# Two-layer pre-activation convolution block (box/spectral convolution, then 10x10-tile spectral convolution) on raw engines with hand-placed semaphores

A Trainium2 kernel in raw Bass, reviewed for correctness before it was run.

## The reference

~~~python
import numpy as np
import jax
import jax.numpy as jnp
def _softmax(x, axis=-1):
    return jax.nn.softmax(x, axis=axis)
def _gelu(x):
    return jax.nn.gelu(x, approximate=True)
def _silu(x):
    return jax.nn.silu(x)
def _sigmoid(x):
    return jax.nn.sigmoid(x)
def _layernorm(x, axis=-1, eps=1e-5):
    m = jnp.mean(x, axis=axis, keepdims=True)
    v = jnp.var(x, axis=axis, keepdims=True)
    return (x - m) / jnp.sqrt(v + eps)
def _scatter_add(tgt, idx, src, axis=0):
    return tgt.at[idx].add(src)
def _segment_sum(src, seg, n):
    return jax.ops.segment_sum(src, seg, n)
kernel_name = 'mk_conv_preact_d2_conv_nchw64_a7d649'
def setup_inputs(seed: int = 0):
    np.random.seed(seed)
    _w = jnp.asarray
    def _rec_inputs():
        import jax
        import jax.numpy as jnp
        _gk = jax.random.key(seed)
        x = -0.0003929 + 0.9999 * jax.random.normal(jax.random.fold_in(_gk, 1), (16, 64, 128, 128), jnp.float32)
        return x
    x = _rec_inputs()
    def _L0_conv_setup():
        import jax, jax.numpy as jnp
        from jax import lax
        import numpy as np
        TRUNC = 16
        key = jax.random.key(seed)
        k1, k2, k3 = jax.random.split(key, 3)
        B, C_in, C_out, H, W, K = (16, 64, 64, 128, 128, 3)
        x = jax.random.normal(k1, (B, C_in, H, W), dtype=jnp.float32)
        conv_w = 0.05 * jax.random.normal(k2, (C_out, C_in, K), dtype=jnp.float32)
        conv_b = 0.05 * jax.random.normal(k3, (C_out,), dtype=jnp.float32)
        bias = jnp.zeros((1,), dtype=jnp.float32)
        return {'x': x, 'conv_w': conv_w, 'conv_b': conv_b, 'bias': bias}
    _L0_conv_all = _L0_conv_setup()
    _L0_conv_in = {k: v for k, v in _L0_conv_all.items() if k in ('conv_w', 'conv_b', 'bias', )}
    del _L0_conv_all
    def _L1_conv_setup():
        import math
        import jax, jax.numpy as jnp
        import numpy as np
        M_TILE = 8
        R_K = 3
        N = M_TILE + R_K - 1
        PAD = 1
        SCALE_BITS = 20
        def _rot_mats(n, inverse):
            sign = 1.0 if inverse else -1.0
            k = np.arange(n)[:, None]
            i = np.arange(n)[None, :]
            ang = sign * 2.0 * np.pi * k * i / n
            ang = (ang + np.pi) % (2.0 * np.pi) - np.pi
            neg = np.zeros((n, n), dtype=bool)
            hi = ang > np.pi / 2
            ang = np.where(hi, ang - np.pi, ang)
            neg |= hi
            lo = ang < -np.pi / 2
            ang = np.where(lo, ang + np.pi, ang)
            neg |= lo
            S = float(2 ** SCALE_BITS)
            lam = np.round(-np.tan(ang / 2.0) * S) / S
            gam = np.round(np.sin(ang) * S) / S
            s = np.where(neg, -1.0, 1.0)
            Mrr = s * (1.0 + lam * gam)
            Mri = s * (2.0 * lam + gam * lam * lam)
            Mir = s * gam
            Mii = s * (1.0 + gam * lam)
            f32 = lambda a: jnp.asarray(a, dtype=jnp.float32)
            return (f32(Mrr), f32(Mri), f32(Mir), f32(Mii))
        FWD_MATS = _rot_mats(N, inverse=False)
        INV_MATS = _rot_mats(N, inverse=True)
        def _t1d(xre, xim, mats, scale):
            Mrr, Mri, Mir, Mii = mats
            if xim is None:
                ore = xre @ Mrr.T
                oim = xre @ Mir.T
            else:
                ore = xre @ Mrr.T + xim @ Mri.T
                oim = xre @ Mir.T + xim @ Mii.T
            if scale != 1.0:
                ore = ore * scale
                oim = oim * scale
            return (ore, oim)
        def _t2d(xre, xim, mats, scale):
            re, im = _t1d(xre, xim, mats, scale)
            re = jnp.swapaxes(re, -1, -2)
            im = jnp.swapaxes(im, -1, -2)
            re, im = _t1d(re, im, mats, scale)
            return (jnp.swapaxes(re, -1, -2), jnp.swapaxes(im, -1, -2))
        def _forward(x, weight_re, weight_im):
            B, C, H, W = x.shape
            O = weight_re.shape[0]
            xp = jnp.pad(x, ((0, 0), (0, 0), (PAD, PAD), (PAD, PAD)))
            Hp, Wp = (H + 2 * PAD, W + 2 * PAD)
            th = max(1, math.ceil((Hp - N) / M_TILE) + 1)
            tw = max(1, math.ceil((Wp - N) / M_TILE) + 1)
            Hq = (th - 1) * M_TILE + N
            Wq = (tw - 1) * M_TILE + N
            if Hq > Hp or Wq > Wp:
                xp = jnp.pad(xp, ((0, 0), (0, 0), (0, Hq - Hp), (0, Wq - Wp)))
            r_idx = (np.arange(th) * M_TILE)[:, None] + np.arange(N)
            c_idx = (np.arange(tw) * M_TILE)[:, None] + np.arange(N)
            tiles = xp[:, :, r_idx[:, None, :, None], c_idx[None, :, None, :]]
            L = th * tw
            tiles = tiles.transpose(0, 2, 3, 1, 4, 5).reshape(B, L, C, N, N)
            Xre, Xim = _t2d(tiles, None, FWD_MATS, 1.0)
            Yre = jnp.einsum('blixy,oixy->bloxy', Xre, weight_re) - jnp.einsum('blixy,oixy->bloxy', Xim, weight_im)
            Yim = jnp.einsum('blixy,oixy->bloxy', Xre, weight_im) + jnp.einsum('blixy,oixy->bloxy', Xim, weight_re)
            ore, _ = _t2d(Yre, Yim, INV_MATS, 1.0 / N)
            start = (R_K - 1) // 2
            out = ore[..., start:start + M_TILE, start:start + M_TILE]
            out = out.reshape(B, th, tw, O, M_TILE, M_TILE)
            out = out.transpose(0, 3, 1, 4, 2, 5).reshape(B, O, th * M_TILE, tw * M_TILE)
            return out[:, :, :H, :W]
        key = jax.random.key(seed)
        k1, k2, k3 = jax.random.split(key, 3)
        B, C, O, H, W = (8, 64, 64, 224, 224)
        x = jax.random.normal(k1, (B, C, H, W), dtype=jnp.float32)
        weight_re = jax.random.normal(k2, (O, C, N, N), dtype=jnp.float32)
        weight_im = jax.random.normal(k3, (O, C, N, N), dtype=jnp.float32)
        return {'x': x, 'weight_re': weight_re, 'weight_im': weight_im}
    _L1_conv_all = _L1_conv_setup()
    _L1_conv_in = {k: v for k, v in _L1_conv_all.items() if k in ('weight_re', 'weight_im', )}
    del _L1_conv_all
    return {
        "x": x,
        "L0_conv_conv_w": _L0_conv_in["conv_w"],
        "L0_conv_conv_b": _L0_conv_in["conv_b"],
        "L0_conv_bias": _L0_conv_in["bias"],
        "L1_conv_weight_re": _L1_conv_in["weight_re"],
        "L1_conv_weight_im": _L1_conv_in["weight_im"],
    }
def reference(x, L0_conv_conv_w, L0_conv_conv_b, L0_conv_bias, L1_conv_weight_re, L1_conv_weight_im):
    import jax
    import jax.numpy as jnp
    def _L0_conv_ref(x, conv_w, conv_b, bias):
        import jax, jax.numpy as jnp
        from jax import lax
        import numpy as np
        TRUNC = 16
        B, C, H, W = x.shape
        K = conv_w.shape[-1]
        w2d = jnp.broadcast_to(conv_w[..., None], conv_w.shape + (K,))
        pad = K // 2
        conv_out = lax.conv_general_dilated(x, w2d, window_strides=(1, 1), padding=[(pad, pad), (pad, pad)], dimension_numbers=('NCHW', 'OIHW', 'NCHW'))
        conv_out = conv_out + conv_b[None, :, None, None]
        x_fft = jnp.fft.fftn(x, axes=(2, 3))[..., :TRUNC, :TRUNC]
        w_pad = jnp.pad(w2d, ((0, 0), (0, 0), (0, H - K), (0, W - K)))
        k_fft = jnp.fft.fftn(w_pad, axes=(2, 3))[..., :TRUNC, :TRUNC]
        out_fft = jnp.einsum('bcxy,kcxy->bkxy', x_fft, k_fft)
        out = jnp.fft.ifftn(out_fft, s=(H, W), axes=(2, 3)).real
        return out + conv_out + bias
    def _L1_conv_ref(x, weight_re, weight_im):
        import math
        import jax, jax.numpy as jnp
        import numpy as np
        M_TILE = 8
        R_K = 3
        N = M_TILE + R_K - 1
        PAD = 1
        SCALE_BITS = 20
        def _rot_mats(n, inverse):
            sign = 1.0 if inverse else -1.0
            k = np.arange(n)[:, None]
            i = np.arange(n)[None, :]
            ang = sign * 2.0 * np.pi * k * i / n
            ang = (ang + np.pi) % (2.0 * np.pi) - np.pi
            neg = np.zeros((n, n), dtype=bool)
            hi = ang > np.pi / 2
            ang = np.where(hi, ang - np.pi, ang)
            neg |= hi
            lo = ang < -np.pi / 2
            ang = np.where(lo, ang + np.pi, ang)
            neg |= lo
            S = float(2 ** SCALE_BITS)
            lam = np.round(-np.tan(ang / 2.0) * S) / S
            gam = np.round(np.sin(ang) * S) / S
            s = np.where(neg, -1.0, 1.0)
            Mrr = s * (1.0 + lam * gam)
            Mri = s * (2.0 * lam + gam * lam * lam)
            Mir = s * gam
            Mii = s * (1.0 + gam * lam)
            f32 = lambda a: jnp.asarray(a, dtype=jnp.float32)
            return (f32(Mrr), f32(Mri), f32(Mir), f32(Mii))
        FWD_MATS = _rot_mats(N, inverse=False)
        INV_MATS = _rot_mats(N, inverse=True)
        def _t1d(xre, xim, mats, scale):
            Mrr, Mri, Mir, Mii = mats
            if xim is None:
                ore = xre @ Mrr.T
                oim = xre @ Mir.T
            else:
                ore = xre @ Mrr.T + xim @ Mri.T
                oim = xre @ Mir.T + xim @ Mii.T
            if scale != 1.0:
                ore = ore * scale
                oim = oim * scale
            return (ore, oim)
        def _t2d(xre, xim, mats, scale):
            re, im = _t1d(xre, xim, mats, scale)
            re = jnp.swapaxes(re, -1, -2)
            im = jnp.swapaxes(im, -1, -2)
            re, im = _t1d(re, im, mats, scale)
            return (jnp.swapaxes(re, -1, -2), jnp.swapaxes(im, -1, -2))
        def _forward(x, weight_re, weight_im):
            B, C, H, W = x.shape
            O = weight_re.shape[0]
            xp = jnp.pad(x, ((0, 0), (0, 0), (PAD, PAD), (PAD, PAD)))
            Hp, Wp = (H + 2 * PAD, W + 2 * PAD)
            th = max(1, math.ceil((Hp - N) / M_TILE) + 1)
            tw = max(1, math.ceil((Wp - N) / M_TILE) + 1)
            Hq = (th - 1) * M_TILE + N
            Wq = (tw - 1) * M_TILE + N
            if Hq > Hp or Wq > Wp:
                xp = jnp.pad(xp, ((0, 0), (0, 0), (0, Hq - Hp), (0, Wq - Wp)))
            r_idx = (np.arange(th) * M_TILE)[:, None] + np.arange(N)
            c_idx = (np.arange(tw) * M_TILE)[:, None] + np.arange(N)
            tiles = xp[:, :, r_idx[:, None, :, None], c_idx[None, :, None, :]]
            L = th * tw
            tiles = tiles.transpose(0, 2, 3, 1, 4, 5).reshape(B, L, C, N, N)
            Xre, Xim = _t2d(tiles, None, FWD_MATS, 1.0)
            Yre = jnp.einsum('blixy,oixy->bloxy', Xre, weight_re) - jnp.einsum('blixy,oixy->bloxy', Xim, weight_im)
            Yim = jnp.einsum('blixy,oixy->bloxy', Xre, weight_im) + jnp.einsum('blixy,oixy->bloxy', Xim, weight_re)
            ore, _ = _t2d(Yre, Yim, INV_MATS, 1.0 / N)
            start = (R_K - 1) // 2
            out = ore[..., start:start + M_TILE, start:start + M_TILE]
            out = out.reshape(B, th, tw, O, M_TILE, M_TILE)
            out = out.transpose(0, 3, 1, 4, 2, 5).reshape(B, O, th * M_TILE, tw * M_TILE)
            return out[:, :, :H, :W]
        return _forward(x, weight_re, weight_im)
    def _gn(v, G=32, eps=1e-5):
        B_, C_, H_, W_ = v.shape
        g = v.reshape(B_, G, C_ // G, H_, W_)
        m = jnp.mean(g, axis=(2, 3, 4), keepdims=True)
        s = jnp.var(g, axis=(2, 3, 4), keepdims=True)
        return ((g - m) / jnp.sqrt(s + eps)).reshape(v.shape)
    def _ln_c(v, eps=1e-6):
        m = jnp.mean(v, axis=1, keepdims=True)
        s = jnp.var(v, axis=1, keepdims=True)
        return (v - m) / jnp.sqrt(s + eps)
    def _ln_t(v, eps=1e-5):
        m = jnp.mean(v, axis=-1, keepdims=True)
        s = jnp.var(v, axis=-1, keepdims=True)
        return (v - m) / jnp.sqrt(s + eps)
    def _to_tokens(v):
        B_, C_, H_, W_ = v.shape
        return v.reshape(B_, C_, H_ * W_).transpose(0, 2, 1)
    def _from_tokens(t, like):
        B_, C_, H_, W_ = like.shape
        return t.transpose(0, 2, 1).reshape(B_, C_, H_, W_)
    x = x + _L0_conv_ref(_gn(x), L0_conv_conv_w, L0_conv_conv_b, L0_conv_bias)
    x = x + _L1_conv_ref(_gn(x), L1_conv_weight_re, L1_conv_weight_im)
    return x
_drawn_inputs = setup_inputs
def setup_inputs(seed=0):
    import zlib
    import numpy as np
    out = dict(_drawn_inputs(seed))
    spreads = {}
    factors = {'L0_conv_conv_b': 2.822}
    for name, (base, spread) in spreads.items():
        noise = np.random.default_rng([zlib.crc32(name.encode()), seed]).standard_normal(out[name].shape)
        drawn = base * np.exp(spread * noise) if base else spread * noise
        out[name] = jnp.asarray(drawn.astype(out[name].dtype))
    for name, factor in factors.items():
        out[name] = (out[name] * factor).astype(out[name].dtype)
    return out
~~~

## The kernel

A first version; none has passed the check yet.

The kernel runs both residual layers for each image without leaving SBUF. Layer 0 is a group norm, a 3-tap row convolution over a width box sum, and a 16x16 truncated-spectrum term added into the same PSUM group through a split-fp16 matmul. Layer 1 is a second group norm followed by 10x10 tile transforms, 50 packed real-frequency products and a cropped inverse added onto the residual. Five engine programs loop over eight trips of two images, with large SBUF regions shared between phases and most hand-overs counted on a semaphore as `it * (U * per_image) + ...`.

~~~python
import math
import numpy as np
import concourse.bass as bass
from concourse import mybir
from contextlib import ExitStack
C, H, W = 64, 128, 128
P = 128
GROUPS = 32
EPS = 1e-5
K0 = 3
TRUNC = 16
M_TILE, N_FREQ = 8, 10
TILES = H // M_TILE
PX = N_FREQ * N_FREQ
SLOTS = PX // 2
HALF = H // 2
ROWPAIRS = H // 2
BLOCKS = ROWPAIRS + 1
GCHUNK = 4
GCHUNKS = -(-BLOCKS // GCHUNK)
CONV_FILLS = ROWPAIRS // 4
PAIRS = TILES * TILES // 2
GRP = 2
T1_FILLS = PAIRS // GRP // 4
FW_FILLS = T1_FILLS // 2
FQ_FILLS = -(-SLOTS // 4)
T2_FILLS = C // 4
IN_FILLS = PAIRS // GRP // 8
INV_N = 96
def transform_matrices(inverse):
    n, sign = N_FREQ, 1.0 if inverse else -1.0
    k = np.arange(n)[:, None]
    i = np.arange(n)[None, :]
    ang = sign * 2.0 * np.pi * k * i / n
    ang = (ang + np.pi) % (2.0 * np.pi) - np.pi
    neg = np.zeros((n, n), dtype=bool)
    hi = ang > np.pi / 2
    ang = np.where(hi, ang - np.pi, ang)
    neg |= hi
    lo = ang < -np.pi / 2
    ang = np.where(lo, ang + np.pi, ang)
    neg |= lo
    size = float(2 ** 20)
    lam = np.round(-np.tan(ang / 2.0) * size) / size
    gam = np.round(np.sin(ang) * size) / size
    s = np.where(neg, -1.0, 1.0)
    out = (s * (1.0 + lam * gam), s * (2.0 * lam + gam * lam * lam), s * gam, s * (1.0 + gam * lam))
    return [m.astype(np.float32).astype(np.float64) for m in out]
def frequency_slots():
    slots, seen = [], set()
    for a in range(N_FREQ):
        for b in range(N_FREQ):
            partner = ((-a) % N_FREQ, (-b) % N_FREQ)
            if (a, b) != partner and partner not in seen:
                seen.add((a, b))
                slots.append(((a, b), (a, b), True))
    h = N_FREQ // 2
    slots.append(((0, 0), (0, h), False))
    slots.append(((h, 0), (h, h), False))
    return slots
def constants():
    f32 = np.float32
    out = {}
    out["ident"] = np.eye(P, dtype=f32)
    out["ident16"] = np.eye(P, dtype=np.float16)
    grp = (np.arange(P) % C) // (C // GROUPS)
    out["gmean"] = (grp[:, None] == grp[None, :]).astype(f32) / (2 * C // GROUPS)
    rr, ri, ir, ii = transform_matrices(False)
    re = np.einsum("bj,ai->ijab", rr, rr) + np.einsum("bj,ai->ijab", ir, ri)
    im = np.einsum("bj,ai->ijab", rr, ir) + np.einsum("bj,ai->ijab", ir, ii)
    fwd = np.zeros((P, 2, SLOTS))
    slots = frequency_slots()
    for n, (k, l, cplx) in enumerate(slots):
        fwd[:PX, 0, n] = re[:, :, k[0], k[1]].reshape(-1)
        fwd[:PX, 1, n] = (im if cplx else re)[:, :, l[0], l[1]].reshape(-1)
    out["fwd"] = fwd.reshape(P, PX).astype(f32)
    rr, ri, ir, ii = transform_matrices(True)
    sc = 1.0 / N_FREQ ** 2
    are = (np.einsum("jb,ia->abij", rr, rr) + np.einsum("jb,ia->abij", ir, ri)) * sc
    aim = (np.einsum("jb,ia->abij", ri, rr) + np.einsum("jb,ia->abij", ii, ri)) * sc
    inv = np.zeros((P, INV_N))
    for n, (k, l, cplx) in enumerate(slots):
        a = are[k[0], k[1], 1:1 + M_TILE, 1:1 + M_TILE].reshape(-1)
        b = (aim if cplx else are)[l[0], l[1], 1:1 + M_TILE, 1:1 + M_TILE].reshape(-1)
        half = 1.0 if cplx else 0.5
        inv[2 * n, :64], inv[2 * n + 1, :64] = half * a, half * b
    out["inv"] = inv.astype(f32)
    th = 2 * np.pi / H
    pos, kk = np.arange(H), np.arange(TRUNC)
    e = np.exp(-1j * th * pos[:, None] * kk[None, :])
    out["dft"] = np.stack([e.real, e.imag], -1).reshape(H, 2 * TRUNC).astype(f32)
    r = np.zeros((2, K0, TRUNC, 4, 2, 4, TRUNC, 2))
    for rih in range(2):
        for a in range(K0):
            for kx in range(TRUNC):
                for riw in range(2):
                    z = (1j ** (rih + riw)) * np.exp(-1j * th * a * kx)
                    for q in range(4):
                        r[rih, a, kx, q, riw, q, kx, 0] = z.real
                        r[rih, a, kx, q, riw, q, kx, 1] = z.imag
    out["taps"] = r.reshape(2 * K0, P, P).transpose(1, 0, 2).reshape(P, 2 * K0 * P).astype(f32)
    g = np.zeros((4, 2, 4, TRUNC, 2, H))
    ph = np.exp(1j * th * kk[:, None] * pos[None, :]) / (H * W)
    for q in range(4):
        g[q, 0, q, :, 0], g[q, 0, q, :, 1] = ph.real, -ph.imag
        g[q, 1, q, :, 0], g[q, 1, q, :, 1] = ph.imag, ph.real
    out["rows"] = g.reshape(8, P, H).transpose(1, 0, 2).reshape(P, 8 * H).astype(f32)
    box = sum(np.exp(-1j * th * b * kk) for b in range(K0))
    d = box[:, None] * np.exp(1j * th * kk[:, None] * pos[None, :])
    base = np.stack([d.real, -d.imag], 1).reshape(2 * TRUNC, W)
    hi = base.astype(np.float16)
    lo = (base - hi.astype(np.float64)).astype(np.float16)
    out["cols"] = np.concatenate([hi, lo, hi, lo], 0)
    return out
def conv_preact_kernel(nc, x, p_w, q_w, cw0, cw1, w_mix, conv_b, bias, c_ident, c_ident16, c_gmean, c_fwd,
                       c_inv, c_dft, c_taps, c_rows, c_cols, out):
    f32, f16 = mybir.dt.float32, mybir.dt.float16
    ALU = mybir.AluOpType
    ACT = mybir.ActivationFunctionType
    B = x.shape[0]
    U = 2
    TRIPS = B // U
    x_v = x.rearrange("(n u) c h w -> n u c h w", u=U)
    out_v = out.rearrange("(n u) c h w -> n u c h w", u=U)
    ctx = ExitStack()
    with ctx:
        def sb(name, shape, dt=f32):
            return ctx.enter_context(nc.sbuf_tensor(name, shape, dt))
        def sem(name):
            return ctx.enter_context(nc.semaphore(name))
        xr = [sb(f"xr{u}", [P, HALF, W]) for u in range(U)]
        xh = [sb(f"xh{r}", [P, 4, W]) for r in range(3)]
        g = [sb(f"g{r}", [P, GCHUNK, W + 2]) for r in range(2)]
        s_x = sb("s_x", [P, BLOCKS * W])
        s = s_x[:, :].rearrange("p (r w) -> p r w", w=W)
        spec = s_x[:, 0:SLOTS * P].rearrange("p (f t) -> p f t", t=P)
        tb = [s_x[:, SLOTS * P + 8 * PX * r:SLOTS * P + 8 * PX * (r + 1)] for r in range(2)]
        u2 = sb("u2", [P, (HALF + 2) * (W + 2)])
        xn = u2[:, :].rearrange("p (r w) -> p r w", w=W + 2)
        qt = u2[:, 0:C * P].rearrange("p (t h o) -> p t h o", h=2, o=C)
        ft = u2[:, 0:C * H // 2].bitcast(f16).rearrange("p (h o) -> p h o", o=C)
        wf = sb("wf", [P, SLOTS, P])
        u3 = sb("u3", [P, PX * C])
        yt = u3[:, :].rearrange("p (o k) -> p o k", k=PX)
        q_in = u3[:, :].rearrange("p (f o) -> p f o", o=P)
        a_t = u3[:, 0:2048].rearrange("p (j n) -> p j n", j=4)
        b_t = u3[:, 2048:4096].rearrange("p (k c) -> p k c", c=C)
        g16 = u3[:, 0:4096].bitcast(f16).rearrange("p (o v k) -> p o v k", v=4, k=2 * TRUNC)
        u_t = u3[:, 4096:4608].rearrange("p (q kx n) -> p q kx n", q=4, n=8)
        y_t = u3[:, 4608:6144].rearrange("p (q n) -> p q n", q=4)
        z_t = u3[:, 6144:6400]
        px = [sb(f"px{r}", [P, 4 * P]) for r in range(2)]
        ident, ident16 = sb("ident", [P, P]), sb("ident16", [P, P], f16)
        gmean, fwd, inv = sb("gmean", [P, P]), sb("fwd", [P, PX]), sb("inv", [P, INV_N])
        dft, taps, rows = sb("dft", [P, 2 * TRUNC]), sb("taps", [P, 2 * K0, P]), sb("rows", [P, 8, H])
        cols = sb("cols", [P, W], f16)
        w0, w1, wm = sb("w0", [P, P]), sb("w1", [P, P]), sb("wm", [P, 2 * K0 * C])
        brow, b1 = sb("brow", [1, C]), sb("b1", [1, 1])
        st = sb("st", [P, HALF // 4, 6])
        sm = [sb(f"sm{n}", [P, 12]) for n in range(2)]
        dcs = sb("dcs", [P, 1])
        ps = [ctx.enter_context(nc.psum_tensor(f"ps{b}", [P, 512], f32)) for b in range(4)]
        pw = [ctx.enter_context(nc.psum_tensor(f"pw{b}", [P, 2, 512], f32)) for b in range(2)]
        wide = [pw[b // 2][:, b % 2, :] for b in range(4)]
        const_in, weight_in, weight_done = sem("const_in"), sem("weight_in"), sem("weight_done")
        pads_set = sem("pads_set")
        x_in = [sem(f"x_in{u}") for u in range(U)]
        xh_in = [sem(f"xh_in{r}") for r in range(3)]
        x_out = [sem(f"x_out{u}") for u in range(U)]
        xh_read = sem("xh_read")
        vec_step = sem("vec_step")
        stat_ready = sem("stat_ready")
        stat_mean = sem("stat_mean")
        v_ready, sd_ready = sem("v_ready"), sem("sd_ready")
        norm_ready = sem("norm_ready")
        pool_step = sem("pool_step")
        g_used = sem("g_used")
        a_done = sem("a_done")
        b_full, b_done = sem("b_full"), sem("b_done")
        uu_full, uu_done = sem("uu_full"), sem("uu_done")
        y_full, y_done = sem("y_full"), sem("y_done")
        z_full, z_done = sem("z_full"), sem("z_done")
        gg_full, hi_done, lo_done = sem("gg_full"), sem("hi_done"), sem("lo_done")
        dup_done = sem("dup_done")
        ft_full, ft_done = sem("ft_full"), sem("ft_done")
        conv_full, conv_done = sem("conv_full"), sem("conv_done")
        xn_mid, xn_ready = sem("xn_mid"), sem("xn_ready")
        t1_full, t1_done = sem("t1_full"), sem("t1_done")
        px_used, fw_even, fw_odd = sem("px_used"), sem("fw_even"), sem("fw_odd")
        fq_full, fq_done = sem("fq_full"), sem("fq_done")
        t2_full, t2_done = sem("t2_full"), sem("t2_done")
        in_full, in_done = sem("in_full"), sem("in_done")
        T1_ALL, FW_ALL, FQ_ALL = GRP * T1_FILLS, GRP * FW_FILLS, GRP * FQ_FILLS
        TB_ALL = T1_ALL // 2
        T2_ALL, IN_ALL = GRP * T2_FILLS, GRP * IN_FILLS
        XH_CHUNKS = C // 4
        def upto(it, u, per_image, k=0):
            return it * (U * per_image) + (u * per_image + k)
        def windows(row, col):
            return bass.AP(tensor=u2[:, :].tensor, offset=row * (W + 2) + col,
                           ap=[[(HALF + 2) * (W + 2), P], [M_TILE, 8], [W + 2, N_FREQ], [1, N_FREQ]])
        block = ctx.enter_context(nc.Block())
        @block.sync
        def _(sp):
            for dst, src in ((ident, c_ident), (gmean, c_gmean), (dft, c_dft), (ident16, c_ident16),
                             (cols, c_cols), (w0, cw0), (w1, cw1), (wm, w_mix), (fwd, c_fwd), (inv, c_inv),
                             (brow, conv_b), (b1, bias)):
                sp.dma_start(dst[:, :], src).then_inc(const_in, 16)
            sp.dma_start(taps[:, :, :], c_taps.rearrange("p (a m) -> p a m", m=P)).then_inc(const_in, 16)
            sp.dma_start(rows[:, :, :], c_rows.rearrange("p (a m) -> p a m", m=H)).then_inc(const_in, 16)
            sp.dma_start(wf[:, :, :], p_w).then_inc(weight_in, 16)
            sp.dma_start(q_in, q_w).then_inc(weight_in, 16)
            with sp.Fori(0, TRIPS) as it:
                for u in range(U):
                    sp.wait_ge(x_out[u], it * 32)
                    for h in range(2):
                        sp.dma_start(xr[u][C * h:C * h + C, :, :],
                                     x_v[it, u, :, HALF * h:HALF * h + HALF, :]).then_inc(x_in[u], 16)
                    for n in range(XH_CHUNKS):
                        m = u * XH_CHUNKS + n
                        if m >= 3:
                            sp.wait_ge(xh_read, upto(it, u, XH_CHUNKS, n - 2))
                        else:
                            sp.wait_ge(xh_read, it * (U * XH_CHUNKS))
                        sp.dma_start(xh[m % 3][:, :, :],
                                     x_v[it, u, 4 * n:4 * n + 4, :, :].rearrange("c h w -> h c w")
                                     ).then_inc(xh_in[m % 3], 16)
        def xh_count(it, m):
            per_trip = [len(range(r, U * XH_CHUNKS, 3)) for r in range(3)][m % 3]
            return it * (16 * per_trip) + 16 * (m // 3 + 1)
        def staggered(n):
            pieces = []
            for par in range(2):
                j, nb = 0, min(GCHUNK, BLOCKS - GCHUNK * n)
                while j < nb:
                    row = 2 * (GCHUNK * n + j) - 1 + par
                    cnt = 1
                    if 0 <= row < H:
                        while j + cnt < nb and row + 2 * cnt < H and (row + 2 * cnt) // HALF == row // HALF:
                            cnt += 1
                        pieces.append((par, j, cnt, row // HALF, row % HALF))
                    else:
                        pieces.append((par, j, cnt, None, None))
                    j += cnt
            return pieces
        POOL = sum(len(staggered(n)) for n in range(GCHUNKS)) + TB_ALL
        @block.gpsimd
        def _(pool):
            pool.wait_ge(pads_set, 1)
            with pool.Fori(0, TRIPS) as it:
                for u in range(U):
                    steps = [0]
                    def link(ins):
                        steps[0] += 1
                        ins.then_inc(pool_step, 1)
                        pool.wait_ge(pool_step, upto(it, u, POOL, steps[0]))
                    pool.wait_ge(norm_ready, upto(it, u, 2, 1))
                    for n in range(GCHUNKS):
                        k = u * GCHUNKS + n
                        if k >= 2:
                            pool.wait_ge(g_used, upto(it, u, GCHUNKS, n - 1))
                        else:
                            pool.wait_ge(g_used, it * (U * GCHUNKS))
                        for par, j, cnt, h, lr in staggered(n):
                            dst = g[k % 2][C * par:C * par + C, j:j + cnt, 1:W + 1]
                            if h is None:
                                link(pool.memset(dst, 0.0))
                            else:
                                link(pool.tensor_scalar(dst, xr[u][C * h:C * h + C, lr:lr + 2 * cnt - 1:2, :],
                                                        sm[0][C * h:C * h + C, 6:7], sm[0][C * h:C * h + C, 8:9],
                                                        ALU.mult, ALU.add))
                    pool.wait_ge(norm_ready, upto(it, u, 2, 2))
                    pool.wait_ge(xn_ready, upto(it, u, 1, 1))
                    for n in range(TB_ALL):
                        if n >= 2:
                            pool.wait_ge(t1_full, upto(it, u, T1_ALL, 2 * (n - 1)))
                        th, tw = 8 * n // TILES, 8 * n % TILES
                        dst = tb[n % 2].rearrange("p (t y x) -> p t y x", t=8, y=N_FREQ)
                        link(pool.tensor_copy(dst, windows(M_TILE * th, M_TILE * tw)))
                    assert steps[0] == POOL, steps[0]
                    for h in range(2):
                        pool.wait_ge(in_done, upto(it, u, IN_ALL, IN_ALL))
                        pool.dma_start(out_v[it, u, :, HALF * h:HALF * h + HALF, :],
                                       xr[u][C * h:C * h + C, :, :]).then_inc(x_out[u], 16)
            for u in range(U):
                pool.wait_ge(x_out[u], 32 * TRIPS)
        VEC = 2 + 5 + 6 + GCHUNKS + 1
        @block.vector
        def _(dve):
            dve.memset(u2[:, :], 0.0)
            for r in range(2):
                dve.memset(g[r][:, :, 0:1], 0.0)
                dve.memset(g[r][:, :, W + 1:W + 2], 0.0)
                dve.memset(px[r][96:P, :], 0.0)
            dve.memset(dcs[:, :], 0.0).then_inc(pads_set, 1)
            dve.wait_ge(weight_in, 32)
            for lo_p, lo_c, op in ((0, 0, ALU.add), (C, C, ALU.add), (0, C, ALU.subtract), (C, 0, ALU.subtract)):
                blk = wf[lo_p:lo_p + C, :, lo_c:lo_c + C]
                ins = dve.tensor_tensor(blk, blk, q_in[lo_p:lo_p + C, :, lo_c:lo_c + C], op)
            ins.then_inc(weight_done, 1)
            dve.wait_ge(const_in, 16 * 14)
            dve.tensor_scalar(brow[:, :], brow[:, :], b1[:, :], float(H * W) / K0, ALU.add, ALU.mult).then_inc(weight_done, 1)
            dve.wait_ge(weight_done, 2)
            with dve.Fori(0, TRIPS) as it:
                for u in range(U):
                    chain = [0]
                    def link(ins):
                        chain[0] += 1
                        ins.then_inc(vec_step, 1)
                        dve.wait_ge(vec_step, upto(it, u, VEC, chain[0]))
                    def norm(n):
                        m = sm[n]
                        dve.bn_aggr(m[:, 0:2], st[:, :, :]).then_inc(stat_ready, 1)
                        dve.wait_ge(stat_mean, upto(it, u, 4, 2 * n + 1))
                        link(dve.tensor_tensor(m[:, 2:3], m[:, 0:1], ps[1][:, 0:1], ALU.subtract))
                        dve.scalar_tensor_tensor(m[:, 3:4], m[:, 2:3], m[:, 2:3], m[:, 1:2],
                                                 ALU.mult, ALU.add).then_inc(stat_ready, 1)
                        dve.tensor_copy(m[:, 9:10], ps[1][:, 0:1])
                        dve.wait_ge(stat_mean, upto(it, u, 4, 2 * n + 2))
                        dve.tensor_scalar(m[:, 4:5], ps[0][:, 0:1], EPS, None, ALU.add).then_inc(v_ready, 1)
                        dve.wait_ge(sd_ready, upto(it, u, 2, n + 1))
                        link(dve.reciprocal(m[:, 6:7], m[:, 5:6]))
                        link(dve.tensor_scalar(m[:, 7:8], m[:, 6:7], m[:, 6:7], m[:, 4:5], ALU.mult, ALU.mult))
                        link(dve.tensor_scalar(m[:, 7:8], m[:, 7:8], -0.5, 1.5, ALU.mult, ALU.add))
                        link(dve.tensor_scalar(m[:, 6:7], m[:, 6:7], m[:, 7:8], None, ALU.mult))
                        return dve.tensor_scalar(m[:, 8:9], m[:, 9:10], m[:, 6:7], -1.0, ALU.mult, ALU.mult)
                    dve.wait_ge(x_in[u], it * 32 + 32)
                    for n in range(HALF // 4):
                        ins = dve.bn_stats(st[:, n, :], xr[u][:, 4 * n:4 * n + 4, :].rearrange("p r w -> p (r w)"))
                    link(ins)
                    link(norm(0))
                    dve.tensor_scalar(dcs[0:C, :], sm[0][0:C, 8:9], float(H * W), None, ALU.mult).then_inc(norm_ready, 1)
                    dve.wait_ge(fq_full, upto(it, u, FQ_ALL))
                    for n in range(GCHUNKS):
                        k = u * GCHUNKS + n
                        nb = min(GCHUNK, BLOCKS - GCHUNK * n)
                        dve.wait_ge(pool_step, upto(it, u, POOL, sum(len(staggered(m)) for m in range(n + 1))))
                        src, dst = g[k % 2], s[:, GCHUNK * n:GCHUNK * n + nb, :]
                        link(dve.tensor_tensor(dst, src[:, 0:nb, 0:W], src[:, 0:nb, 1:W + 1], ALU.add))
                        ins = dve.tensor_tensor(dst, dst, src[:, 0:nb, 2:W + 2], ALU.add)
                        ins.then_inc(g_used, 1)
                    for q in range(4):
                        dve.wait_ge(y_full, upto(it, u, 4, q + 1))
                        dve.tensor_copy(y_t[:, q, :], wide[q][:, 0:2 * K0 * C]).then_inc(y_done, 1)
                    dve.wait_ge(z_full, upto(it, u, 1, 1))
                    link(dve.tensor_copy(z_t, wide[0][:, 0:4 * C]))
                    dve.tensor_tensor(z_t[0:1, 0:C], z_t[0:1, 0:C], brow[:, :], ALU.add).then_inc(z_done, 1)
                    for q in range(4):
                        dve.wait_ge(hi_done, upto(it, u, 4, q + 1))
                        dst = g16.rearrange("p o v (kg q r) -> p v q r kg o", q=4, r=2)
                        src = wide[q].rearrange("p (r kg o) -> p r kg o", r=2, kg=4)
                        ins = dve.tensor_tensor(dst[:, 2, q, :], src, dst[:, 0, q, :], ALU.subtract)
                        ins.then_inc(lo_done, 1)
                    for n in range(8):
                        dve.wait_ge(ft_full, upto(it, u, 8, n + 1))
                        dve.tensor_copy(ft[:, :, 8 * n:8 * n + 8].rearrange("p h o -> p o h"),
                                        ps[2 + n % 2][:, :].bitcast(f16).rearrange("p (o h) -> p o h", h=H)
                                        ).then_inc(ft_done, 1)
                    for n in range(CONV_FILLS):
                        h, j = n % 2, n // 2
                        dve.wait_ge(conv_full, upto(it, u, CONV_FILLS, n + 1))
                        for par in range(2):
                            dst = xr[u][C * h:C * h + C, 8 * j + par:8 * j + 8:2, :]
                            ins = dve.tensor_tensor(dst, ps[n % 2][C * par:C * par + C, :].rearrange("p (r w) -> p r w", w=W),
                                                    dst, ALU.add)
                        ins.then_inc(conv_done, 1)
                        if h == 1:
                            dve.wait_ge(conv_done, upto(it, u, CONV_FILLS, n + 1))
                            for m in (2 * j, 2 * j + 1):
                                ins = dve.bn_stats(st[:, m, :], xr[u][:, 4 * m:4 * m + 4, :].rearrange("p r w -> p (r w)"))
                    link(ins)
                    dve.memset(xn[:, :, 0:1], 0.0)
                    dve.memset(xn[:, :, W + 1:W + 2], 0.0)
                    dve.memset(xn[0:C, 0:1, 1:W + 1], 0.0)
                    dve.memset(xn[C:P, HALF + 1:HALF + 2, 1:W + 1], 0.0)
                    norm(1).then_inc(norm_ready, 1)
                    def spectra(grp):
                        for n in range(0, FW_FILLS, 2):
                            k = grp * FW_FILLS + n
                            dve.wait_ge(px_used, upto(it, u, T1_ALL, 2 * (k + 1)))
                            if n == 0 and grp > 0:
                                dve.wait_ge(fq_full, upto(it, u, FQ_ALL, grp * FQ_FILLS))
                            for h in range(2):
                                src = pw[n % 2][C * h:C * h + C, :, 0:4 * PX].rearrange("p b (t v f) -> p v f b t", v=2, f=SLOTS)
                                for v in range(2):
                                    dst = spec[C * v:C * v + C, :, 64 * h + 8 * n:64 * h + 8 * n + 8].rearrange("p f (b t) -> p f b t", b=2)
                                    ins = dve.tensor_copy(dst, src[:, v])
                            ins.then_inc(fw_even, 1)
                    def result(grp):
                        for n in range(IN_FILLS):
                            k = grp * IN_FILLS + n
                            dve.wait_ge(in_full, upto(it, u, IN_ALL, k + 1))
                            th, tw = (grp * 64 + 8 * n) // TILES, (8 * n) % TILES
                            dst = xr[u][:, M_TILE * th:M_TILE * th + M_TILE, M_TILE * tw:M_TILE * tw + 64].rearrange(
                                "p y (t x) -> p t y x", t=8)
                            src = ps[n % 2][:, :].rearrange("p (t y x) -> p t y x", t=8, y=M_TILE)
                            dve.tensor_tensor(dst, src, dst, ALU.add).then_inc(in_done, 1)
                    spectra(0)
                    spectra(1)
                    result(0)
                    result(1)
                    assert chain[0] == VEC, chain[0]
        @block.scalar
        def _(act):
            act.wait_ge(pads_set, 1)
            with act.Fori(0, TRIPS) as it:
                for u in range(U):
                    def root(n):
                        act.wait_ge(v_ready, upto(it, u, 2, n + 1))
                        act.activation(sm[n][:, 5:6], sm[n][:, 4:5], ACT.Sqrt).then_inc(sd_ready, 1)
                    def norm_copy(dst, src, scale):
                        return act.activation(dst, src, ACT.Copy, scale=scale)
                    act.wait_ge(weight_done, 2)
                    act.wait_ge(t2_full, upto(it, u, T2_ALL))
                    for q in range(4):
                        act.wait_ge(xh_read, upto(it, u, XH_CHUNKS, 4 * (q + 1)))
                        act.copy(a_t[:, q, :], wide[q]).then_inc(a_done, 1)
                    for q in range(4):
                        act.wait_ge(b_full, upto(it, u, 4, q + 1))
                        dst = b_t[:, :, 16 * q:16 * q + 16].rearrange("p k (g cc) -> p cc g k", cc=4)
                        src = ps[2 + q % 2][:, :].rearrange("p (cc g k) -> p cc g k", cc=4, g=4)
                        act.copy(dst, src).then_inc(b_done, 1)
                    root(0)
                    act.wait_ge(norm_ready, upto(it, u, 2, 1))
                    act.wait_ge(uu_full, upto(it, u, 1, 1))
                    norm_copy(u_t, wide[0].rearrange("p (kx q n) -> p q kx n", q=4, n=8), sm[0][:, 6:7]).then_inc(uu_done, 1)
                    act.wait_ge(uu_done, upto(it, u, 2, 1))
                    act.activation(u_t[:, 0, 0, 0:1], u_t[:, 0, 0, 0:1], ACT.Identity, bias=dcs[:, :]).then_inc(uu_done, 1)
                    for q in range(4):
                        act.wait_ge(gg_full, upto(it, u, 4, q + 1))
                        dst = g16.rearrange("p o v (kg q r) -> p v q r kg o", q=4, r=2)
                        src = wide[q].rearrange("p (r kg o) -> p r kg o", r=2, kg=4)
                        act.copy(dst[:, 0, q, :], src)
                        act.copy(dst[:, 1, q, :], src).then_inc(hi_done, 1)
                    act.wait_ge(lo_done, upto(it, u, 4, 4))
                    act.copy(g16[:, :, 3, :], g16[:, :, 2, :]).then_inc(dup_done, 1)
                    root(1)
                    act.wait_ge(norm_ready, upto(it, u, 2, 2))
                    act.wait_ge(conv_full, upto(it, u, CONV_FILLS, CONV_FILLS))
                    act.activation(xn[:, 1:HALF + 1, 1:W + 1], xr[u][:, :, :], ACT.Identity,
                                   bias=sm[1][:, 8:9], scale=sm[1][:, 6:7]).then_inc(xn_mid, 1)
                    act.wait_ge(xn_mid, upto(it, u, 1, 1))
                    act.copy(xn[C:P, 0, 1:W + 1], xn[0:C, HALF, 1:W + 1])
                    act.copy(xn[0:C, HALF + 1, 1:W + 1], xn[C:P, 1, 1:W + 1]).then_inc(xn_ready, 1)
                    def pixels_and_spectra(grp):
                        for n in range(T1_FILLS + 1):
                            if n < T1_FILLS:
                                k = grp * T1_FILLS + n
                                act.wait_ge(t1_full, upto(it, u, T1_ALL, k + 1))
                                if k >= 2:
                                    act.wait_ge(px_used, upto(it, u, T1_ALL, k - 1))
                                act.copy(px[n % 2][0:PX, :], ps[2 + n % 2][0:PX, :]).then_inc(t1_done, 1)
                            if n >= 4 and n % 4 == 0:
                                m = n // 2 - 1
                                k = grp * FW_FILLS + m
                                act.wait_ge(px_used, upto(it, u, T1_ALL, 2 * (k + 1)))
                                if m == 1 and grp > 0:
                                    act.wait_ge(fq_full, upto(it, u, FQ_ALL, grp * FQ_FILLS))
                                for h in range(2):
                                    src = pw[m % 2][C * h:C * h + C, :, 0:4 * PX].rearrange("p b (t v f) -> p v f b t", v=2, f=SLOTS)
                                    for v in range(2):
                                        dst = spec[C * v:C * v + C, :, 64 * h + 8 * m:64 * h + 8 * m + 8].rearrange("p f (b t) -> p f b t", b=2)
                                        ins = act.copy(dst, src[:, v])
                                ins.then_inc(fw_odd, 1)
                    def products(grp):
                        for n in range(FQ_FILLS):
                            k = grp * FQ_FILLS + n
                            nf = min(4, SLOTS - 4 * n)
                            act.wait_ge(fq_full, upto(it, u, FQ_ALL, k + 1))
                            if n == 0 and grp > 0:
                                act.wait_ge(t2_full, upto(it, u, T2_ALL, grp * T2_FILLS))
                            src = wide[n % 4][:, 0:nf * P].rearrange("p (f v o) -> p f v o", f=nf, v=2)
                            dst = yt[:, :, 8 * n:8 * n + 2 * nf].rearrange("p o (f v) -> p f v o", v=2)
                            act.copy(dst, src).then_inc(fq_done, 1)
                    def transposed(grp):
                        for n in range(T2_FILLS):
                            k = grp * T2_FILLS + n
                            act.wait_ge(t2_full, upto(it, u, T2_ALL, k + 1))
                            if n == 0:
                                act.wait_ge(in_full if grp else t1_full,
                                            upto(it, u, IN_ALL, IN_FILLS) if grp else upto(it, u, T1_ALL, T1_ALL))
                            act.copy(qt[0:PX, :, :, 4 * n:4 * n + 4].rearrange("p t h o -> p o h t"),
                                     ps[2 + n % 2][0:PX, :].rearrange("p (o h t) -> p o h t", o=4, h=2)).then_inc(t2_done, 1)
                    pixels_and_spectra(0)
                    products(0)
                    pixels_and_spectra(1)
                    transposed(0)
                    products(1)
                    transposed(1)
        @block.tensor
        def _(pe):
            pe.wait_ge(const_in, 16 * 14)
            with pe.Fori(0, TRIPS) as it:
                for u in range(U):
                    def mean(n):
                        for j in range(2):
                            pe.wait_ge(stat_ready, upto(it, u, 4, 2 * n + j + 1))
                            pe.matmul(ps[1 - j][:, 0:1], gmean[:, :], sm[n][:, 0:1] if j == 0 else sm[n][:, 3:4],
                                      start=True, stop=True).then_inc(stat_mean, 1)
                    pe.wait_ge(fq_done, upto(it, u, FQ_ALL))
                    for n in range(XH_CHUNKS):
                        q, gq = n // 4, n % 4
                        m = u * XH_CHUNKS + n
                        pe.wait_ge(xh_in[m % 3], xh_count(it, m))
                        ins = pe.matmul(wide[q][32 * gq:32 * gq + 32, :], dft[:, :],
                                        xh[m % 3][:, :, :].rearrange("p c w -> p (c w)"), start=True, stop=True)
                        ins.then_inc(xh_read, 1)
                    pe.wait_ge(t2_done, upto(it, u, T2_ALL))
                    for q in range(4):
                        pe.wait_ge(a_done, upto(it, u, 4, q + 1))
                        if q >= 2:
                            pe.wait_ge(b_done, upto(it, u, 4, q - 1))
                        for cc in range(4):
                            ins = pe.transpose(ps[2 + q % 2][:, P * cc:P * cc + P], a_t[:, q, P * cc:P * cc + P], ident[:, :])
                        ins.then_inc(b_full, 1)
                    pe.wait_ge(in_done, upto(it, u, IN_ALL))
                    mean(0)
                    pe.wait_ge(b_done, upto(it, u, 4, 4))
                    for kx in range(TRUNC):
                        ins = pe.matmul(wide[0][:, 32 * kx:32 * kx + 32], b_t[:, 2 * kx:2 * kx + 2, :].rearrange("p k c -> p (k c)"),
                                        dft[:, :], start=True, stop=True)
                    ins.then_inc(uu_full, 1)
                    pe.wait_ge(uu_done, upto(it, u, 2, 2))
                    for q in range(4):
                        pe.matmul(wide[q][:, 0:2 * K0 * C], u_t[:, q, :, :].rearrange("p kx n -> p (kx n)"), wm[:, :],
                                  start=True, stop=True).then_inc(y_full, 1)
                    pe.wait_ge(y_done, upto(it, u, 4, 4))
                    for n in range(2 * K0):
                        ins = pe.matmul(wide[0][:, 0:4 * C].rearrange("p (q o) -> p q o", o=C), taps[:, n, :],
                                        y_t[:, :, C * n:C * n + C], start=(n == 0), stop=(n == 2 * K0 - 1))
                    ins.then_inc(z_full, 1)
                    pe.wait_ge(z_done, upto(it, u, 1, 1))
                    for q in range(4):
                        for r in range(2):
                            ins = pe.matmul(wide[q][:, 4 * C * r:4 * C * r + 4 * C], rows[:, 2 * q + r, :], z_t,
                                            start=True, stop=True)
                        ins.then_inc(gg_full, 1)
                    pe.wait_ge(dup_done, upto(it, u, 1, 1))
                    for n in range(8):
                        if n >= 2:
                            pe.wait_ge(ft_done, upto(it, u, 8, n - 1))
                        bank = ps[2 + n % 2][:, :].bitcast(f16)
                        for j in range(8):
                            ins = pe.transpose(bank[:, P * j:P * j + P], g16[:, 8 * n + j, :, :].rearrange("p v k -> p (v k)"),
                                               ident16[:, :])
                        ins.then_inc(ft_full, 1)
                    pe.wait_ge(ft_done, upto(it, u, 8, 8))
                    pe.wait_ge(g_used, upto(it, u, GCHUNKS, GCHUNKS))
                    for n in range(CONV_FILLS):
                        h, j = n % 2, n // 2
                        r = 32 * h + 4 * j
                        if n >= 2:
                            pe.wait_ge(conv_done, upto(it, u, CONV_FILLS, n - 1))
                        bank = ps[n % 2]
                        pe.matmul(bank[:, :], w0[:, :], s[:, r:r + 4, :].rearrange("p r w -> p (r w)"), start=True, stop=False)
                        pe.matmul(bank[:, :], w1[:, :], s[:, r + 1:r + 5, :].rearrange("p r w -> p (r w)"), start=False, stop=False)
                        for i in range(4):
                            ins = pe.matmul(bank[:, W * i:W * i + W],
                                            ft[:, 2 * (r + i):2 * (r + i) + 2, :].rearrange("p par o -> p (par o)"),
                                            cols[:, :], start=False, stop=(i == 3))
                        ins.then_inc(conv_full, 1)
                    pe.wait_ge(conv_done, upto(it, u, CONV_FILLS, CONV_FILLS))
                    mean(1)
                    def pixels_and_spectra(grp):
                        for n in range(T1_FILLS + 1):
                            if n < T1_FILLS:
                                k = grp * T1_FILLS + n
                                if k >= 2:
                                    pe.wait_ge(t1_done, upto(it, u, T1_ALL, k - 1))
                                pe.wait_ge(pool_step, upto(it, u, POOL, POOL - TB_ALL + k // 2 + 1))
                                for j in range(4):
                                    tile = tb[(k // 2) % 2][:, PX * (4 * (k % 2) + j):PX * (4 * (k % 2) + j) + PX]
                                    ins = pe.transpose(ps[2 + n % 2][0:PX, P * j:P * j + P], tile, ident[:, :])
                                ins.then_inc(t1_full, 1)
                            if n >= 1:
                                m = n - 1
                                k = grp * FW_FILLS + m // 2
                                if m % 2 == 0 and k >= 2:
                                    pe.wait_ge(fw_odd if k % 2 else fw_even, upto(it, u, FW_ALL // 2, k // 2))
                                if m == 0 and grp == 1:
                                    pe.wait_ge(fq_done, upto(it, u, FQ_ALL, FQ_FILLS))
                                pe.wait_ge(t1_done, upto(it, u, T1_ALL, grp * T1_FILLS + m + 1))
                                for j in range(4):
                                    ins = pe.matmul(pw[(m // 2) % 2][:, m % 2, PX * j:PX * j + PX],
                                                    px[m % 2][:, P * j:P * j + P], fwd[:, :], start=True, stop=True)
                                ins.then_inc(px_used, 1)
                    def products(grp):
                        pe.wait_ge(fw_even, upto(it, u, FW_ALL // 2, (grp + 1) * FW_FILLS // 2))
                        pe.wait_ge(fw_odd, upto(it, u, FW_ALL // 2, (grp + 1) * FW_FILLS // 2))
                        for n in range(FQ_FILLS):
                            k = grp * FQ_FILLS + n
                            if n >= 4:
                                pe.wait_ge(fq_done, upto(it, u, FQ_ALL, k - 3))
                            for j in range(min(4, SLOTS - 4 * n)):
                                ins = pe.matmul(wide[n % 4][:, P * j:P * j + P], spec[:, 4 * n + j, :], wf[:, 4 * n + j, :],
                                                start=True, stop=True)
                            ins.then_inc(fq_full, 1)
                    def transposed(grp):
                        pe.wait_ge(fq_done, upto(it, u, FQ_ALL, (grp + 1) * FQ_FILLS))
                        for n in range(T2_FILLS):
                            k = grp * T2_FILLS + n
                            if n >= 2:
                                pe.wait_ge(t2_done, upto(it, u, T2_ALL, k - 1))
                            elif n == 0:
                                pe.wait_ge(t1_done, upto(it, u, T1_ALL, T1_ALL))
                            for j in range(4):
                                ins = pe.transpose(ps[2 + n % 2][0:PX, P * j:P * j + P], yt[:, 4 * n + j, :], ident[:, :])
                            ins.then_inc(t2_full, 1)
                    def inverse(grp):
                        pe.wait_ge(t2_done, upto(it, u, T2_ALL, (grp + 1) * T2_FILLS))
                        for n in range(IN_FILLS):
                            k = grp * IN_FILLS + n
                            if k >= 2:
                                pe.wait_ge(in_done, upto(it, u, IN_ALL, k - 1))
                            for j in range(8):
                                t = 8 * n + j
                                nn = INV_N if j < 7 else 64
                                ins = pe.matmul(ps[n % 2][:, 64 * j:64 * j + nn],
                                                qt[:, t, :, :].rearrange("p h o -> p (h o)"),
                                                inv[:, 0:nn], start=True, stop=True)
                            ins.then_inc(in_full, 1)
                    pe.wait_ge(norm_ready, upto(it, u, 2, 2))
                    pe.wait_ge(xn_ready, upto(it, u, 1, 1))
                    pe.wait_ge(weight_done, 2)
                    pixels_and_spectra(0)
                    products(0)
                    pixels_and_spectra(1)
                    transposed(0)
                    products(1)
                    inverse(0)
                    transposed(1)
                    inverse(1)
_OUT = "out_dram"
def kernel(x, L0_conv_conv_w, L0_conv_conv_b, L0_conv_bias, L1_conv_weight_re, L1_conv_weight_im):
    import numpy as _np
    import concourse.bacc as _bacc
    from concourse import mybir as _mybir
    from concourse.bass_utils import run_bass_kernel_spmd as _run
    x = _np.ascontiguousarray(x)
    cw = _np.asarray(L0_conv_conv_w).transpose(1, 2, 0)
    cw0 = _np.zeros((2, C, 2, C), _np.float32)
    cw1 = _np.zeros((2, C, 2, C), _np.float32)
    cw0[0, :, 0], cw0[1, :, 0], cw0[1, :, 1] = cw[:, 0], cw[:, 1], cw[:, 0]
    cw1[0, :, 0], cw1[0, :, 1], cw1[1, :, 1] = cw[:, 2], cw[:, 1], cw[:, 2]
    mix = _np.zeros((2, C, 2, K0, C), _np.float32)
    mix[0, :, 0], mix[1, :, 1] = cw, cw
    wre = _np.asarray(L1_conv_weight_re).transpose(1, 2, 3, 0)
    wim = _np.asarray(L1_conv_weight_im).transpose(1, 2, 3, 0)
    p_w = _np.zeros((2, C, SLOTS, 2, C), _np.float32)
    q_w = _np.zeros((2, C, SLOTS, 2, C), _np.float32)
    for n, (k, l, cplx) in enumerate(frequency_slots()):
        for lane, f in enumerate((k, l)):
            m = ((-f[0]) % N_FREQ, (-f[1]) % N_FREQ)
            p_w[lane, :, n, lane], q_w[lane, :, n, lane] = wre[:, f[0], f[1]], wre[:, m[0], m[1]]
            if cplx:
                a, b = wim[:, f[0], f[1]], wim[:, m[0], m[1]]
                p_w[lane, :, n, 1 - lane], q_w[lane, :, n, 1 - lane] = (a, b) if lane == 0 else (b, a)
    arrays = {
        "x": x, "p_w": p_w.reshape(P, SLOTS, P), "q_w": q_w.reshape(P, SLOTS, P), "cw0": cw0.reshape(P, P),
        "cw1": cw1.reshape(P, P), "w_mix": mix.reshape(P, 2 * K0 * C),
        "conv_b": _np.asarray(L0_conv_conv_b).reshape(1, C), "bias": _np.asarray(L0_conv_bias).reshape(1, 1),
    }
    tables = constants()
    for name in ("ident", "ident16", "gmean", "fwd", "inv", "dft", "taps", "rows", "cols"):
        arrays["c_" + name] = tables[name]
    nc = _bacc.Bacc("TRN2", target_bir_lowering=False, num_devices=1)
    args, given = [], {}
    for name, a in arrays.items():
        a = _np.ascontiguousarray(a)
        given[f"in_{name}_dram"] = a
        args.append(nc.dram_tensor(f"in_{name}_dram", a.shape, _mybir.dt.from_np(a.dtype), kind="ExternalInput").ap())
    args.append(nc.dram_tensor(_OUT, x.shape, _mybir.dt.float32, kind="ExternalOutput").ap())
    nc.disable_value_cache = True
    conv_preact_kernel(nc, *args)
    r = _run(nc, [given], core_ids=[0])
    return r.results[0][_OUT]
~~~

## The check

The check is the build for the chip, then a run in the instruction-level simulator with its race detector on. The run must end, and the outputs must be finite and agree with the reference within bounds. The ways it can end:

A. it passes
B. a data race: two accesses to the same memory (SBUF, PSUM or DRAM) that nothing orders, a PSUM bank conflict among them
C. a semaphore race: a wait that different increments can meet, or an increment or clear that is not ordered with a wait and can change what the wait sees
D. deadlock or hang: instructions wait on each other for ever, whether the build finds the cycle, the simulator stops, or the run times out
E. NaN or inf turns up in an output or on the way
F. wrong values: finite, but they differ from the reference by more than the check allows
G. a read of memory that was never written or still holds another tile's data, or an access out of bounds
H. the build refuses the kernel: no space, an operand or instruction that the hardware rules do not allow, or a check of the builder such as low-precision accumulation
I. the chip stops the program with an error

## The review, before the run

**Space.** The SBUF tensors sum to about 211,656 bytes per partition, against about 208 KiB usable (the Trainium skill, "SBUF — State Buffer": 224 KiB less 16 KiB of scratch). This is tight but fits. PSUM is exactly 4 + 2×2 = 8 banks.

**Counts per image.**
- DVE links are 1+5+1 (first norm), 17, 1, 1 and 5, which gives 31 = `VEC`.
- Pool has 36 staggered pieces (chunks 0 and 8 have three, chunk 16 has two) plus 16 tile copies, so `POOL` = 52.
- `fw_even` and `fw_odd` get 8 each, `fq` 26, `t1`, `px_used` and `t2` 32 each, and `in` 16. All match their `upto` strides.
- The three `xh_in` semaphores get 11, 11 and 10 DMAs per trip, as `xh_count` computes. Every DMA wait is for a full total.

**Shared SBUF.**
- `u3`: `q_in` is released by `weight_done`. `a_t` waits on the previous `t2_full`. `g16` overwrites `a_t` and `b_t` only after `uu_full`. `yt` comes after `fq_full`, and group 1 also waits `t2_full`.
- `u2`: `ft` is written after DVE has consumed every `in_full`. `xn` waits for all of `conv_full`. `qt` waits `t1_full` at `T1_ALL`, which implies all Pool window reads are done; group 1 waits `in_full`.
- `s_x`: `s` waits the previous image's `fq_full`. `tb` slot n waits `t1_full` at 2(n-1), the exact last reader. `spec` in group 1 waits `fq_full` on both DVE and ACT.
- `xr[u]`: reload waits `x_out[u]`, which follows `in_done`.

**PSUM banks.**
- `wide` passes through a_done, uu_done, y_done, z_done, dup_done, the fw counters and fq_done in order. `pw[k%2]` is refilled only after `k//2` evacuations by its owner, DVE for even and ACT for odd.
- `ps[2]` and `ps[3]` pass from b_done to ft_done, t1_done and t2_done. `transposed(1)` lacks its own `t2_done` wait at n=0, but `inverse(0)` has already waited for 16.
- `ps[0]` and `ps[1]` pass from in_done to the means, conv_done, the means again, norm_ready and in_done.
- ACT and DVE read the same `wide[q]` for the hi and lo parts, but DVE waits `hi_done`, which rides on ACT's second copy.

**Same-engine hazards.** Dependent DVE steps in `norm`, the box sum and `z_t` are linked. The `bn_stats` of the second norm waits `conv_done`. ACT waits `uu_done` and `xn_mid` before rereading its own output.

**Deadlock.** PE and ACT run phases in compatible order. At n=7, PE needs `fw_odd` ≥ 1, which ACT posts at n=4 after `px_used` = 4, and PE reaches that count at n=4. The group 1 phases close the same way.

**Uninitialised reads.** `px[96:128]` is zeroed before ACT writes rows 0–99. `qt` rows 100–127 hold finite `xn` data, because `xn` is fully covered by interior, halo and pad writes; they meet zero rows of `inv`. `dcs[64:]` is zero.

**Arithmetic.**
- `cw0`/`cw1` reproduce rows 2r-1..2r+2.
- The bias scale H·W/3 cancels against box(0) = 3.
- `taps` rows (kx, q, riw) match the Y output partitions.
- The hi, hi, lo, lo order against cols hi, lo, hi, lo gives all four products.
- Slot symmetrisation gives Wre+Wre' and ±(Wim−Wim'), with half weight on self-conjugate slots.
- The crop 1:9 and the 1/N² scale match the reference.

**Least trust.** The inverse writes `ps[n % 2][:, 64 * j:64 * j + nn]` with nn = 96, so each matmul spills 32 zero columns into the next tile's area. The next matmul has `start=True` and PE writes land in order (the Trainium skill, "PSUM — Partial Sum Buffer"), so those columns are overwritten. The last matmul uses 64 and ends at 512, and DVE reads only after `in_full`.

The conv group mixes fp32 and fp16 matmuls with one whole-bank start, which the same rules allow. Remaining doubts are builder acceptance of `ACT.Copy` with a pointer scale, partition-shifted Pool operands and the SBUF margin of about 1,200 bytes.

A 62%, B 8%, C 3%, D 5%, E 2%, F 7%, G 3%, H 9%, I 1%.
Forecast: A

## The result

The version passed the check.

## Why

The only run shown is the passing one: no earlier try and no run with a part left out. The reasons below come from reading the code, and every slip named is not run.

**The two group means.** `pe.matmul(ps[1 - j][:, 0:1], ...)` puts the mean in `ps[1]` and the variance in `ps[0]`. After posting the second `stat_ready`, DVE still reads `ps[1]` in `dve.tensor_copy(m[:, 9:10], ps[1][:, 0:1])`, and PE may already be writing the other bank. With one bank for both, nothing would order that copy against the second matmul.

**The forward pipeline.** PE refills `pw[k%2]` behind `fw_odd if k % 2 else fw_even` at `k // 2`. Each semaphore has one incrementing engine, ACT or DVE, so a count names a particular evacuation. With a single shared counter, two increments from one engine could have stood for one from each.

The order also avoids a cycle. PE issues the transposes of fill n before the matmuls of fill n-1, and ACT evacuates an odd fill only at n = 4, 8, 12, 16. At n = 4, ACT waits for `px_used` 4. PE reaches that with m = 3, which needs only `t1_done` 4, already posted by ACT. Asking for `px_used` 6 there would have closed a cycle. PE would need `t1_done` 6, and ACT posts the sixth copy only after this evacuation.

**The `tb` slots.** Pool copy n overwrites the slot of copy n-2, which fills 2(n-2) and 2(n-2)+1 read. The wait for `2 * (n - 1)` on `t1_full` is therefore exact; one less could leave the second reader in flight. `POOL - TB_ALL + k // 2 + 1` skips the 36 staggered steps and counts the copy that PE needs.

**Region `u2`.** It is `ft`, then `xn`, then `qt` in each image.
- DVE writes `ft` only after it has consumed the previous image's last `in_full`.
- ACT writes `xn` after `norm_ready` 2. That count also implies DVE's final residual adds into `xr`. The neighbouring `conv_full` wait alone would not, because PE posts its last count after waiting only for `conv_done` 14 of 16.
- ACT writes `qt` after `t1_full` reaches `T1_ALL`, which implies that every Pool window read has finished. Group 1 waits for `in_full` at `IN_FILLS`.
- Rows 100 to 127 of `qt` still hold finite `xn` values and meet zero rows of `inv`.

**PSUM accumulation.** In the conv group only the whole-bank `w0` matmul carries `start=True`. The row matmuls with `cols` use `start=False`, so they add. By the rule the review cites, a `start=True` there would overwrite that row's convolution sum.

**The inverse spill.** Widths of 96 write 32 zero columns into the next slot. The next matmul, in ascending `j`, overwrites them. `nn = INV_N if j < 7 else 64` stops at column 512; 96 at `j = 7` would run to 544, past the bank.

**Numbers.** The result of `ACT.Sqrt` passes through `dve.reciprocal` and one Newton step, r·(1.5 − 0.5·v·r²), which shrinks a small error in the root. The hi, hi, lo, lo fp16 parts against hi, lo, hi, lo in `cols` supply all four partial products.

**Not settled.** The pass shows neither the margin to the error bounds nor which waits are redundant.

## On a chip

A simulator pass does not show the chip's timing, and no chip run is shown. The Pool engine writes `g` at `C * par` from `xr` at `C * h`, so input and output can start 64 partitions apart; the Trainium skill, "GPSIMD Engine Reference", gives each core its own 16 partitions for ordinary compute and does not say how such an operand pair behaves in silicon. That concern rests on the code and that page.

## The review in hindsight

The forecast was right. What supported it was working the reuse counts out with numbers. The review counted `POOL` = 36 + 16 with the odd chunks named, matched `VEC` = 31 to the links, called the `tb` wait at 2(n-1) "the exact last reader", and followed each large region through its owners. It also picked out the 96-column inverse as the least trustworthy place and closed it with write order and the 64-column last matmul.

Two steps were thinner than they looked. "The conv group mixes fp32 and fp16 matmuls with one whole-bank start, which the same rules allow" leans on rules about the written bits. Those settle where a matmul adds, and say nothing about mixing operand types. The pass shows that the build and simulator accept it.

The deadlock paragraph traced one point, n = 7, and then said that group 1 closes "the same way". Group 1 brings waits of its own, such as `in_full` in ACT's `transposed`, which PE satisfies because `inverse(0)` stands before `transposed(1)`.

The review also left the `Sqrt` accuracy and its Newton correction unmentioned. None of these gaps changed the outcome.

## What to carry to other kernels

When one memory region serves several phases, list its owners in order and compute, for each overwrite, the semaphore value at which the last reader has finished; a count one too low is a race unless something else orders the two. When two engines evacuate alternate buffers, check that each has its own semaphore, so that a count identifies an evacuation. In a PSUM bank shared by several matmuls, check which one carries the start flag and that any columns written beyond a slot are overwritten before the bank is read and end inside the bank.
